# A change to a kernel

A Trainium2 kernel in raw Bass. Each change is traced through the code before it is run; then its result is given, and at the end why.

## The inputs

The reference program's inputs, by name, type and shape:

~~~text
x: float32 [4, 1024, 256]
ctx_768: float32 [4, 77, 192]
L0_attn_wq: float32 [256, 256]
L0_attn_wk: float32 [256, 256]
L0_attn_wv: float32 [256, 256]
L0_attn_wo: float32 [256, 256]
L0_xattn_Wq: float32 [256, 1024]
L0_xattn_Wk: float32 [192, 1024]
L0_xattn_Wv: float32 [192, 1024]
L0_xattn_Wo: float32 [1024, 256]
L0_xattn_bo: float32 [256]
L0_ffn_Wr: float32 [256, 8]
L0_ffn_br: float32 [8]
L0_ffn_W1: float32 [8, 256, 1024]
L0_ffn_b1: float32 [8, 1024]
L0_ffn_W2: float32 [8, 1024, 256]
L0_ffn_b2: float32 [8, 256]
~~~

## The kernel

This version passes the check below. Parts that the changes do not touch are left out, as marked.

~~~python
from contextlib import ExitStack
# ... lines 2 to 7 stand in the diff
ACT = mybir.ActivationFunctionType
AX = mybir.AxisListType.X
P = 128
EPS = 1e-5
NORM_MIN = 64.0
DENOM_MIN = 1e-6
def decoder_layer(nc, x, ctx_in, wq, wk, wv, wo, Wq, Wk, Wv, Wo, bo, Wr, br, W1, b1, W2, b2, out):
    B, N, C = x.shape
    H = 16
    D = C // H
    S = 32
    NK, CE = ctx_in.shape[1:]
    CEH = CE // 2
    INNER = Wq.shape[1]
    E, _, FF = W1.shape
    T = N // P
    CT = C // P
    G = H // 4
    QW = 512
    QH = N // QW
    QUADS = G * QH * T
    HP = H // 2
    FT = FF // P
    NKEY = H * NK
    PT = -(-NKEY // P)
    LAST = NKEY - (PT - 1) * P
    ctx = ExitStack()
    with ctx:
# ... lines 36 to 83 stand in the diff
        std = sb("std", [P, T])
        rstd = sb("rstd", [P, T])
# ... lines 86 to 93 stand in the diff
        xsum = sb("xsum", [P, CT])
        route_s = sb("route_s", [1, E])
        route_m = sb("route_m", [1, 8])
        route_i = sb("route_i", [1, 8], U32)
# ... lines 98 to 116 stand in the diff
            dve_step=1, batch_done=4,
# ... lines 118 to 126 stand in the diff
        def after(eng, name, n):
            assert 0 < n <= PER[name]
            eng.wait_ge(sem[name], n)
        def batch_end(eng):
# ... lines 131 to 140 stand in the diff
            for i, w in enumerate((wq, wk, wv)):
                sp.dma_start(w_nat[:, i], w.rearrange("(c p) i -> p c i", p=P)).then_inc(once["weights"], 16)
            sp.wait_ge(once["setup"], 1)
            for c in range(CT):
                for g in range(G):
                    sp.dma_start(wo_pad[:, c, g, :, 0:D], wo[c * P:(c + 1) * P, g * 4 * D:(g + 1) * 4 * D]
# ... lines 147 to 167 stand in the diff
                sp.dma_start(b1_rows[:, :], b1[bass.ds(e, 1)].rearrange("a (f p) -> (a f) p", p=P)).then_inc(sem["w_in"], 16)
                sp.dma_start(b2_sb[:, :], b2[bass.ds(e, 1)].to_broadcast([P, C])).then_inc(sem["w_in"], 16)
                sp.dma_start(W2_sb, W2[bass.ds(e, 1)].rearrange("a (f p) o -> p (a f) o", p=P)).then_inc(sem["w_in"], 16)
                for half in range(2):
                    t0 = half * T // 2
                    after(sp, "y_res", t0 + T // 2)
                    sp.dma_start(out[bass.ds(b, 1)].rearrange("a (t p) c -> p (a t) c", p=P)[:, t0:t0 + T // 2],
                                 x_res[:, t0:t0 + T // 2, :]).then_inc(sem["stored"], 16)
# ... lines 176 to 183 left out
        def _(pool):
            done = [0]
            def setup(ins):
                done[0] += 1
                ins.then_inc(once["setup"], 1)
                pool.wait_ge(once["setup"], done[0])
            setup(pool.memset(wo_pad, 0.0))
# ... lines 191 to 196 stand in the diff
                                     pattern=[[-S, 4], [0, S]], channel_multiplier=1))
# ... lines 198 to 215 stand in the diff
                for q in range(QUADS):
                    after(pool, "z_out", q + 1)
                    zt = root[:, q % NBUF, 2 * QW:4 * QW]
                    pool.tensor_tensor(zt, zt, zt, ALU.mult).then_inc(sem["z_sq"], 1)
                after(pool, "xhat", 2 * T)
                pool.tensor_tensor(x_res[:, :, :], x_res[:, :, :],
                                   bo_sb[:, None, :].to_broadcast([P, T, C]), ALU.add).then_inc(sem["bo_added"], 1)
# ... lines 223 to 228 left out
        def _(act):
# ... lines 230 to 233 left out
            for i in range(2):
                act.wait_ge(once["wtr"], 4 + i)
                act.activation(woT[:, 2 * i:2 * i + 2, :], PS[:, 3 + i, :].rearrange("p (g o) -> p g o", g=2),
                               ACT.Copy).then_inc(once["wtr_out"], 1)
            for i in range(4):
# ... lines 239 to 244 stand in the diff
                    act.activation(std[:, :], meanvar[:, :, 1], ACT.Sqrt, bias=EPS).then_inc(sem["std"], 1)
                def xT_out(i, t):
                    after(act, "tr", i * T + t + 1)
                    act.activation(xT[:, :, t * P:(t + 1) * P], PS[:, t % 2, 0:C].rearrange("p (c n) -> p c n", c=CT),
                                   ACT.Copy).then_inc(sem["xt"], 1)
                layer_norm_std(0)
                xT_out(0, 0)
                for t in range(T):
# ... lines 253 to 257 left out
                    src = PS[:, 2 + t % 2, :]
# ... lines 259 to 266 stand in the diff
                    after(act, "trq", f + 1)
                    act.activation(qT[:, g, half * 512:(half + 1) * 512], PS[:, f % 2, :], ACT.Copy
                                   ).then_inc(sem["q_ready"], 1)
# ... lines 270 to 281 left out
                for q in range(QUADS):
                    square(q)
# ... lines 284 to 305 stand in the diff
                def p_out(t, i):
                    n = min(4, PT - 4 * i)
# ... lines 308 to 332 left out
                                   bias=b1_sb[:, f // 2:f // 2 + 1]).then_inc(sem["h_out"], 1)
# ... lines 334 to 339 stand in the diff
                    steps[0] += 1
                    ins.then_inc(sem["dve_step"], 1)
                    after(dve, "dve_step", steps[0])
                def tile_stats(src, t):
# ... lines 344 to 359 left out
                after(dve, "x_in", 16)
                for t in range(T - 1):
                    tile_stats(x_raw, t)
                step(tile_stats(x_raw, T - 1))
# ... lines 364 to 396 stand in the diff
                                      ).then_inc(sem["g_ready"], 1)
# ... lines 398 to 409 stand in the diff
                    after(dve, "sc_dve", q + 1)
                    if q >= NBUF:
                        after(dve, "pv", q - NBUF + 1)
# ... lines 413 to 430 stand in the diff
                                      ).then_inc(sem["o_res"], 1)
# ... lines 432 to 456 left out
                for t in range(T):
                    after(dve, "xsc", t + 1)
# ... lines 459 to 466 stand in the diff
                                      pmax[:, t % 2, :].rearrange("p (c h) -> p c h", c=4)[:, :, :, None]
                                      .to_broadcast([P, 4, 4, NK]), ALU.subtract).then_inc(sem["shifted"], 1)
# ... lines 469 to 487 left out
        def _(pe):
# ... lines 489 to 496 left out
            for i in range(2):
                for g in (2 * i, 2 * i + 1):
                    for o in range(CT):
                        last = pe.transpose(PS[:, 3 + i, (g % 2) * C + o * P:(g % 2) * C + (o + 1) * P],
                                            wo_pad[:, o, g].rearrange("p j s -> p (j s)"), ident[:, :])
                last.then_inc(once["wtr"], 1)
            for i in range(4):
                if i == 3:
                    pe.wait_ge(once["wtr_out"], 1)
                for h in (2 * i, 2 * i + 1):
                    for c in range(CT):
# ... lines 508 to 514 stand in the diff
                    if i * T + t >= 2:
                        after(pe, "xt", i * T + t - 1)
                    for c in range(CT):
                        last = pe.transpose(PS[:, t % 2, c * P:(c + 1) * P], x_hat[:, t, c * P:(c + 1) * P], ident[:, :])
                    last.then_inc(sem["tr"], 1)
                transpose_x(0, 0)
                for t in range(T):
# ... lines 522 to 532 left out
                    for c in range(CT):
                        last = pe.matmul(PS[:, 4 + t % 2, 0:C], xT[:, c, t * P:(t + 1) * P], wqkvT[:, c, 2 * C:3 * C],
                                         start=(c == 0), stop=(c == CT - 1))
                    last.then_inc(sem["v"], 1)
                after(pe, "nlow", 1)
                pe.transpose(PS[0:1, 6, 0:P], norm_low[:, :], ident[:, :]).then_inc(sem["nlowT"], 1)
                after(pe, "xt", T)
# ... lines 540 to 593 stand in the diff
                    for j in range(4):
                        mm = pe.matmul(acc[j * S:(j + 1) * S, :], v_aug[:, kt, 4 * g + j, :],
                                       root[:, q % NBUF, j * QW:(j + 1) * QW], start=False, stop=(kt == T - 1),
                                       skip_group_check=True)
                    mm.then_inc(sem["pv"], 1)
# ... lines 599 to 652 stand in the diff
                        after(pe, "o_res", t - 1)
                    for g in range(G):
# ... lines 655 to 661 stand in the diff
                def x_scores(t):
                    if t >= 1:
                        after(pe, "shifted", t)
# ... lines 665 to 671 stand in the diff
                    after(pe, "xnorm", t + 1)
                    for i in range(3):
                        if 3 * t + i >= 2:
                            after(pe, "pt_out", 3 * t + i - 1)
                        for k in range(4 * i, min(4 * i + 4, PT)):
                            n = P if k < PT - 1 else LAST
                            last = pe.transpose(PS[0:n, 4 + (3 * t + i) % 2, (k % 4) * P:(k % 4 + 1) * P],
                                                prob[:, t % 3, k * P:k * P + n], ident[:, :])
# ... lines 680 to 686 stand in the diff
                    for k in range(PT):
                        n = P if k < PT - 1 else LAST
                        last = pe.matmul(PS[:, 6 + t % 2, 0:C], pT[0:n, t % 2, k, :], Nb[0:n, k, :],
# ... lines 690 to 695 stand in the diff
# ... lines 696 to 741 left out
    for i, (shape, dtype) in enumerate(_OUTS):
# ... lines 743 to 747 left out
~~~

## The check

Each version is built for the chip and then run in the instruction-level simulator with its race detector on. The run must end, and the outputs must be finite and agree with the reference within bounds. A version can fail by a data race, a semaphore race, a deadlock, NaN or inf, wrong values, a read of memory that it has not written, or a refusal by the build. The simulator fills memory that was never written with NaN and refuses most reads of bytes that still belong to an earlier tile.

## Change 1, to the kernel above

~~~diff
--- before.py
+++ after.py
@@ -2,6 +2,7 @@
 import concourse.bass as bass
 from concourse import mybir
 F32 = mybir.dt.float32
+BF16 = mybir.dt.bfloat16
 I32 = mybir.dt.int32
 U32 = mybir.dt.uint32
 ALU = mybir.AluOpType
@@ -36,48 +37,60 @@
         def sb(name, shape, dt=F32):
             return ctx.enter_context(nc.sbuf_tensor(name, shape, dt))
         ident = sb("ident", [P, P])
+        ident16 = sb("ident16", [P, P], BF16)
         wqkvT = sb("wqkvT", [P, CT, 3 * C])
         woT = sb("woT", [P, G, C])
-        WqT = sb("WqT", [P, HP, C])
-        Wk_sb = sb("Wk_sb", [CEH, 2, INNER])
-        Wv_sb = sb("Wv_sb", [CEH, 2, INNER])
-        Wo_sb = sb("Wo_sb", [P, HP, C])
         Wr_sb = sb("Wr_sb", [P, CT, E])
         br_sb = sb("br_sb", [1, E])
         bo_sb = sb("bo_sb", [P, C])
         neg_block = sb("neg_block", [P, P])
         den_pick = sb("den_pick", [P, P])
-        row_mask = sb("row_mask", [P, 1])
         x_raw = sb("x_raw", [P, T, C])
         x_res = sb("x_res", [P, T, C])
         x_hat = sb("x_hat", [P, T, C])
         xT = sb("xT", [P, CT, N])
         arena_a = sb("arena_a", [P, T * 2 * H * S])
-        feat = arena_a[:, :].rearrange("p (t h s) -> p t h s", t=T, h=2 * H)
+        feat = arena_a[:, :].rearrange("p (w g t j s) -> p w g t j s", w=2, g=G, t=T, j=4)
         m_w = CT * NKEY
-        Mb = arena_a[:, 0:m_w].rearrange("p (c h k) -> p c h k", c=CT, h=H)
+        Mb = arena_a[:, 0:m_w].rearrange("p (c k) -> p c k", c=CT)
         Nb = arena_a[:, m_w:m_w + PT * C].rearrange("p (i o) -> p i o", i=PT)
         pT = arena_a[:, m_w + PT * C:m_w + PT * C + 2 * PT * P].rearrange("p (b i q) -> p b i q", b=2, i=PT)
         v_aug = sb("v_aug", [P, T, H, S])
+        NF, NS = D + 2, 6
+        KR = NS * NF
         arena_b = sb("arena_b", [P, 2 * G * N])
+        arena_s = sb("arena_s", [P, 7680])
         qT = arena_b[:, 0:G * N].rearrange("p (g n) -> p g n", g=G)
-        kT = arena_b[:, G * N:2 * G * N].rearrange("p (g n) -> p g n", g=G)
+        opT = (arena_b[:, G * N:2 * G * N].bitcast(BF16).rearrange("p (w j n) -> p w j n", w=2, j=4),
+               arena_s[:, 0:G * N].bitcast(BF16).rearrange("p (w j n) -> p w j n", w=2, j=4))
+        n_parts = 2 * T * 4 * KR // 2
+        parts = arena_s[:, G * N:G * N + n_parts].bitcast(BF16).rearrange(
+            "p (w x s f) -> p w x s f", w=2, x=T * 4, s=NS)
+        rest = sb("rest", [P, 2, T * 4, NF])
         hT = arena_b[:, :].rearrange("p (f n) -> p f n", f=FT)
         oT = sb("oT", [P, G, N])
         NBUF = 3
         arena_t = sb("arena_t", [P, NBUF * 4 * QW])
         root = arena_t[:, :].rearrange("p (b j q) -> p b (j q)", b=NBUF, j=4)
         sq = arena_t[:, 0:2 * 2 * C].rearrange("p (b c) -> p b c", b=2)
-        kx = arena_t[:, 0:HP * NK].rearrange("p (h k) -> p h k", h=HP)
-        vx = arena_t[:, HP * NK:2 * HP * NK].rearrange("p (h k) -> p h k", h=HP)
-        n_rows = arena_t[0:NK, 2 * HP * NK:2 * HP * NK + H * C].rearrange("p (h o) -> p h o", h=H)
+        Wq_nat = arena_a[:, 0:CT * INNER].rearrange("p (c i) -> p c i", c=CT)
+        Wk_sb = arena_a[0:CEH, 2048:4096].rearrange("p (c i) -> p c i", c=2)
+        Wv_sb = arena_a[0:CEH, 4096:6144].rearrange("p (c i) -> p c i", c=2)
+        Wo_sb = arena_a[:, 6144:8192].rearrange("p (h o) -> p h o", h=HP)
+        w_nat = arena_b[:, 0:3 * CT * C].rearrange("p (w c i) -> p w c i", w=3, c=CT)
+        wo_pad = arena_b[:, 2048:2048 + CT * G * P].rearrange("p (c g j s) -> p c g j s", c=CT, g=G, j=4)
+        WqT = arena_b[:, 4096:4096 + HP * C].rearrange("p (h c) -> p h c", h=HP)
+        ctxT = arena_b[0:CEH, 6144:6144 + 2 * B * NK].rearrange("p (c b k) -> p c b k", c=2, b=B)
+        ctx_sb = arena_b[0:NK, 3072:3072 + B * CE].rearrange("p (b c) -> p b c", b=B)
+        kx = arena_t[:, 0:HP * B * NK].rearrange("p (h b k) -> p h b k", h=HP, b=B)
+        vx = arena_t[:, HP * B * NK:2 * HP * B * NK].rearrange("p (h b k) -> p h b k", h=HP, b=B)
         prob = arena_t[:, 0:3 * NKEY].rearrange("p (b k) -> p b k", b=3)
         W1_sb = arena_t[:, 0:CT * FF].rearrange("p (c f) -> p c f", c=CT)
         W2_sb = arena_t[:, CT * FF:CT * FF + FT * C].rearrange("p (f o) -> p f o", f=FT)
         Gm = sb("Gm", [P, G, P])
-        norms = sb("norms", [P, T, 2 * H])
-        one_minus = sb("one_minus", [P, T, 2 * H])
-        inv = sb("inv", [P, T, 2 * H])
+        norms = sb("norms", [P, 2, G, T, 4])
+        one_minus = sb("one_minus", [P, 2, G, T, 4])
+        inv = sb("inv", [P, 2, G, T, 4])
         recip_den = sb("recip_den", [P, QW])
         stats = sb("stats", [P, T, 6])
         meanvar = sb("meanvar", [P, T, 2])
@@ -86,8 +99,6 @@
         norm_low = sb("norm_low", [P, 1])
         low1 = sb("low1", [1, 1])
         fast_flag = sb("fast_flag", [1, 1], I32)
-        ctx_sb = sb("ctx_sb", [NK, CE])
-        ctxT = sb("ctxT", [CEH, 2, NK])
         pmax = sb("pmax", [P, 2, H])
         psumr = sb("psumr", [P, 2, H])
         pinv = sb("pinv", [P, 2, H])
@@ -98,19 +109,23 @@
         b1_rows = sb("b1_rows", [FT, P])
         b1_sb = sb("b1_sb", [P, FT])
         b2_sb = sb("b2_sb", [P, C])
-        n_dram = nc.dram_tensor("n_rows_dram", (NKEY, C), F32, kind="Internal").ap()
+        n_dram = nc.dram_tensor("n_rows_dram", (B, NKEY, C), F32, kind="Internal").ap()
+        m_dram = nc.dram_tensor("m_cols_dram", (B, C, NKEY), F32, kind="Internal").ap()
+        n_stage = [oT[0:NK, :, :].rearrange("p g n -> p (g n)").rearrange("p (h o) -> p h o", h=H),
+                   arena_s[0:NK, 0:H * C].rearrange("p (h o) -> p h o", h=H)]
+        m_stage = arena_s[:, 0:B * NKEY].rearrange("p (b h k) -> p b h k", b=B, h=H)
+        SETS = (("n", 0, 0), ("m", 0, 1), ("n", 1, 0), ("m", 1, 1), ("n", 2, 0), ("n", 3, 1))
         PS = ctx.enter_context(nc.psum_tensor("PS", [P, 8, 512], F32))
         PER = dict(
-            x_in=16, ctx_loaded=16, presets=4,
+            x_in=16, presets=4,
             stats=3, std=3, xhat=3 * T, tr=3 * T, xt=3 * T,
             qk=T, v=T, squares=T, qk_out=T, norm=T, v_out=T,
             nlow=1, nlowT=1, flag=1, scaled=2,
-            trq=2 * G, trk=2 * G, q_ready=2 * G, k_ready=2 * G, gmat=G, g_ready=G,
+            trq=2 * G, q_ready=2 * G, gmat=G, g_ready=G, split=G * 4, tr6=8 * G, op_ready=8 * G,
             sc_act=QUADS, sc_dve=QUADS, squared=QUADS, z_out=QUADS, z_sq=QUADS, rooted=QUADS, pv=QUADS,
-            acc_out=G * QH, den=G * QH, rden=G * QH, o_ready=G * QH,
+            acc_out=G * QH, den=G * QH, rden=2 * G * QH, o_ready=G * QH,
             oproj=T, o_res=T,
-            ctx_tr=1, ctx_t=1, kxp=2, vxp=2, kx_out=2, vx_out=2, mprod=8, m_out=8, nprod=HP, n_out=HP,
-            n_stored=16, n_in=32, bo_added=1,
+            mn_in=48, bo_added=1,
             xsc=T, xmax=T, shifted=T, xexp=T, xsum=T, xinv=T, xnorm=T, ptr=3 * T, pt_out=3 * T, xo=T, x_res=T,
             xs=1, rsc=1, route=1, w_in=64, b1_tr=1, b1_out=1, b2_added=1,
             h_prod=2 * FT, h_out=2 * FT, y=T, y_res=T, stored=32,
@@ -118,9 +133,9 @@
         )
         sem = {k: ctx.enter_context(nc.semaphore("s_" + k)) for k in PER}
         once = {k: ctx.enter_context(nc.semaphore("s_" + k)) for k in
-                ("weights", "setup", "wtr", "wtr_out")}
-        SETUP_STEPS = 17
-        PER["dve_step"] = 3 * (T + 2) + 3 + 6 + 3
+                ("weights", "setup", "wtr", "wtr_out", "kvx", "kvx_out", "mn", "m_out", "n_out", "mn_stored")}
+        SETUP_STEPS = 13
+        PER["dve_step"] = 3 * (T + 2) + 3 + 6 + 3 + 5 * G
         go, gone = (ctx.enter_context(nc.semaphore("s_" + k)) for k in ("go", "gone"))
         first, last_sem = sem["x_in"].num, sem["batch_done"].num
         assert last_sem - first == len(sem) - 1
@@ -131,10 +146,7 @@
             eng.drain().then_inc(sem["batch_done"], 1)
             eng.wait_ge(go, 1)
             eng.sem_inc(gone, 1)
-        w_nat = arena_b[:, 0:4 * CT * C].rearrange("p (w c i) -> p w c i", w=4, c=CT)
-        wo_pad = arena_b[:, 4 * CT * C:4 * CT * C + CT * G * P].rearrange("p (c g j s) -> p c g j s", c=CT, g=G, j=4)
-        Wq_nat = arena_a[:, 0:CT * INNER].rearrange("p (c i) -> p c i", c=CT)
-        N_WEIGHT_DMAS = 3 + CT * G + 1 + 2 + 1 + 3
+        N_WEIGHT_DMAS = 3 + CT * G + 1 + 2 + 1 + 3 + 1
         block = ctx.enter_context(nc.Block())
         @block.sync
         def _(sp):
@@ -147,21 +159,34 @@
                                  .rearrange("p (j d) -> p j d", j=4)).then_inc(once["weights"], 16)
             sp.dma_start(Wq_nat, Wq.rearrange("(c p) i -> p c i", p=P)).then_inc(once["weights"], 16)
             for dst, w in ((Wk_sb, Wk), (Wv_sb, Wv)):
-                sp.dma_start(dst[:, :, :], w.rearrange("(c p) i -> p c i", p=CEH)).then_inc(once["weights"], 16)
-            sp.dma_start(Wo_sb[:, :, :], Wo.rearrange("(h p) o -> p h o", p=P)).then_inc(once["weights"], 16)
+                sp.dma_start(dst, w.rearrange("(c p) i -> p c i", p=CEH)).then_inc(once["weights"], 16)
+            sp.dma_start(Wo_sb, Wo.rearrange("(h p) o -> p h o", p=P)).then_inc(once["weights"], 16)
             sp.dma_start(Wr_sb[:, :, :], Wr.rearrange("(c p) e -> p c e", p=P)).then_inc(once["weights"], 16)
             sp.dma_start(br_sb[:, :], br.rearrange("(a e) -> a e", a=1)).then_inc(once["weights"], 16)
             sp.dma_start(bo_sb[:, :], bo.rearrange("(a c) -> a c", a=1).to_broadcast([P, C])).then_inc(once["weights"], 16)
+            sp.dma_start(ctx_sb, ctx_in.rearrange("b k c -> k b c")).then_inc(once["weights"], 16)
+            done_n, done_m = 0, 0
+            for kind, i, st in SETS:
+                if kind == "n":
+                    done_n += H // 2
+                    sp.wait_ge(once["n_out"], done_n)
+                    sp.dma_start(n_dram[i].rearrange("(h k) o -> k h o", h=H), n_stage[st]).then_inc(once["mn_stored"], 16)
+                else:
+                    done_m += H
+                    sp.wait_ge(once["m_out"], done_m)
+                    sp.dma_start(m_dram[:, i * P:(i + 1) * P, :].rearrange("b p k -> p b k"),
+                                 m_stage.rearrange("p b h k -> p b (h k)")).then_inc(once["mn_stored"], 16)
+            sp.wait_ge(once["mn_stored"], 16 * len(SETS))
             with sp.Fori(0, B) as b:
                 sp.dma_start(x_raw[:, :, :], x[bass.ds(b, 1)].rearrange("a (t p) c -> p (a t) c", p=P)
                              ).then_inc(sem["x_in"], 16)
-                sp.dma_start(ctx_sb[:, :], ctx_in[bass.ds(b, 1)].rearrange("a k c -> (a k) c")).then_inc(sem["ctx_loaded"], 16)
-                after(sp, "n_out", HP)
-                sp.dma_start(n_dram.rearrange("(h k) o -> k h o", h=H), n_rows).then_inc(sem["n_stored"], 16)
-                after(sp, "n_stored", 16)
-                sp.dma_start(Nb[:, 0:PT - 1, :], n_dram[0:(PT - 1) * P, :].rearrange("(i p) o -> p i o", p=P)
-                             ).then_inc(sem["n_in"], 16)
-                sp.dma_start(Nb[0:LAST, PT - 1, :], n_dram[(PT - 1) * P:NKEY, :]).then_inc(sem["n_in"], 16)
+                after(sp, "split", 4 * G)
+                after(sp, "gmat", G)
+                sp.dma_start(Mb, m_dram[bass.ds(b, 1)].rearrange("a (c p) k -> p (a c) k", p=P)).then_inc(sem["mn_in"], 16)
+                sp.dma_start(Nb[:, 0:PT - 1, :], n_dram[bass.ds(b, 1), 0:(PT - 1) * P, :]
+                             .rearrange("a (i p) o -> p (a i) o", p=P)).then_inc(sem["mn_in"], 16)
+                sp.dma_start(Nb[0:LAST, PT - 1, :], n_dram[bass.ds(b, 1), (PT - 1) * P:NKEY, :]
+                             .rearrange("a p o -> (a p) o")).then_inc(sem["mn_in"], 16)
                 after(sp, "route", 1)
                 e = sp.value_load(route_i[0:1, 0:1], min_val=0, max_val=E - 1)
                 sp.dma_start(W1_sb, W1[bass.ds(e, 1)].rearrange("a (c p) f -> p (a c) f", p=P)).then_inc(sem["w_in"], 16)
@@ -191,6 +216,7 @@
             setup(pool.memset(ident[:, :], 0.0))
             setup(pool.affine_select(out=ident[:, :], in_=ident[:, :], compare_op=ALU.not_equal, fill=1.0,
                                      base=0, pattern=[[-1, P]], channel_multiplier=1))
+            setup(pool.tensor_copy(ident16[:, :], ident[:, :]))
             setup(pool.memset(den_pick[:, :], 0.0))
             pick = den_pick[:, :].rearrange("p (j m) -> p j m", j=4)
             setup(pool.affine_select(out=pick, in_=pick, compare_op=ALU.not_equal, fill=1.0, base=-D,
@@ -198,18 +224,16 @@
             setup(pool.memset(neg_block[:, :], 0.0))
             for j in range(4):
                 setup(pool.memset(neg_block[j * S:(j + 1) * S, j * S:(j + 1) * S], -1.0))
-            setup(pool.memset(row_mask[:, :], 1.0))
-            for j in range(4):
-                setup(pool.affine_select(out=row_mask[:, :], in_=row_mask[:, :], compare_op=ALU.not_equal, fill=0.0,
-                                         base=-(j * S + D + 2), pattern=[[0, 1]], channel_multiplier=1))
             setup(pool.memset(v_aug[:, :, :, D:S].rearrange("p t h s -> p (t h) s"), 0.0))
             setup(pool.memset(v_aug[:, :, :, D:D + 1].rearrange("p t h s -> p (t h) s"), 1.0))
             assert done[0] == SETUP_STEPS
-            pool.wait_ge(once["wtr_out"], 9)
+            pool.wait_ge(once["m_out"], 2 * H)
+            pool.wait_ge(once["n_out"], B * H // 2)
             with pool.Fori(0, B) as b:
-                presets = ((feat[:, :, :, D + 3:S].rearrange("p t h s -> p (t h) s"), 0.0),
-                           (feat[:, :, :, D + 2:D + 3].rearrange("p t h s -> p (t h) s"), 1.0),
-                           (feat[:, :, 0:H, D + 1:D + 2], 1.0), (feat[:, :, H:2 * H, D:D + 1], 2.0))
+                flat = feat.rearrange("p w g t j s -> p (w g t j) s")
+                half = flat.shape[1] // 2
+                presets = ((flat[:, :, D + 3:S], 0.0), (flat[:, :, D + 2:D + 3], 1.0),
+                           (flat[:, 0:half, D + 1:D + 2], 1.0), (flat[:, half:2 * half, D:D + 1], 2.0))
                 for i, (places, value) in enumerate(presets):
                     pool.memset(places, value).then_inc(sem["presets"], 1)
                     after(pool, "presets", i + 1)
@@ -239,6 +263,28 @@
                 act.wait_ge(once["wtr"], 6 + i)
                 act.activation(WqT[:, 2 * i:2 * i + 2, :], PS[:, (5 + i) % 8, :].rearrange("p (g o) -> p g o", g=2),
                                ACT.Copy).then_inc(once["wtr_out"], 1)
+            for c in range(2):
+                act.wait_ge(once["wtr"], 10 + c)
+                act.activation(ctxT[:, c], PS[0:CEH, 1 + c, 0:B * NK].rearrange("p (b k) -> p b k", b=B), ACT.Copy
+                               ).then_inc(once["wtr_out"], 1)
+            for i in range(2 * HP):
+                act.wait_ge(once["kvx"], i + 1)
+                act.activation((kx, vx)[i // HP][:, i % HP], PS[:, i % 4, 0:B * NK].rearrange("p (b k) -> p b k", b=B),
+                               ACT.Copy).then_inc(once["kvx_out"], 1)
+            at, stored = 0, 0
+            for n, (kind, i, st) in enumerate(SETS):
+                if kind == "m":
+                    at += H
+                    continue
+                if n >= 2:
+                    act.wait_ge(once["mn_stored"], 16 * (n - 1))
+                for k in range(H // 2):
+                    at += 1
+                    act.wait_ge(once["mn"], at)
+                    heads = 4 * (k // 2) + k % 2
+                    act.activation(n_stage[st][:, heads:heads + 3:2, :],
+                                   PS[0:NK, 4 + k % 4, :].rearrange("p (h o) -> p h o", h=2), ACT.Copy
+                                   ).then_inc(once["n_out"], 1)
             with act.Fori(0, B) as b:
                 def layer_norm_std(i):
                     after(act, "stats", i + 1)
@@ -259,8 +305,8 @@
                     act.activation(sq[:, t % 2, :], src, ACT.Square).then_inc(sem["squares"], 1)
                     if t == 0:
                         after(act, "presets", 4)
-                    act.activation(feat[:, t, 0:H, 0:D], src[:, 0:C].rearrange("p (h d) -> p h d", h=H), ACT.Copy)
-                    act.activation(feat[:, t, H:2 * H, 0:D], src[:, C:2 * C].rearrange("p (h d) -> p h d", h=H),
+                    act.activation(feat[:, 0, :, t, :, 0:D], src[:, 0:C].rearrange("p (g j d) -> p g j d", g=G, j=4), ACT.Copy)
+                    act.activation(feat[:, 1, :, t, :, 0:D], src[:, C:2 * C].rearrange("p (g j d) -> p g j d", g=G, j=4),
                                    ACT.Copy, scale=-4.0).then_inc(sem["qk_out"], 1)
                 for f in range(2 * G):
                     half, g = f // G, f % G
@@ -284,22 +330,6 @@
                     if q >= 1:
                         take_root(q - 1)
                 take_root(QUADS - 1)
-                after(act, "ctx_tr", 1)
-                act.activation(ctxT[:, :, :], PS[0:CEH, 0, 0:2 * NK].rearrange("p (c k) -> p c k", c=2), ACT.Copy
-                               ).then_inc(sem["ctx_t"], 1)
-                for i in range(2):
-                    after(act, "kxp", i + 1)
-                    act.activation(kx[:, 4 * i:4 * i + 4, :], PS[:, 1 + i, 0:4 * NK].rearrange("p (h k) -> p h k", h=4),
-                                   ACT.Copy).then_inc(sem["kx_out"], 1)
-                for i in range(2):
-                    after(act, "vxp", i + 1)
-                    act.activation(vx[:, 4 * i:4 * i + 4, :], PS[:, 3 + i, 0:4 * NK].rearrange("p (h k) -> p h k", h=4),
-                                   ACT.Copy).then_inc(sem["vx_out"], 1)
-                for i in range(HP):
-                    after(act, "nprod", i + 1)
-                    act.activation(n_rows[:, 4 * (i // 2) + i % 2:4 * (i // 2) + i % 2 + 3:2, :],
-                                   PS[0:NK, 2 * (i // 2 % 2) + i % 2, :].rearrange("p (h o) -> p h o", h=2), ACT.Copy
-                                   ).then_inc(sem["n_out"], 1)
                 layer_norm_std(1)
                 for t in range(T):
                     xT_out(1, t)
@@ -334,6 +364,18 @@
                 batch_end(act)
         @block.vector
         def _(dve):
+            at = 0
+            for n, (kind, i, st) in enumerate(SETS):
+                if kind == "n":
+                    at += H // 2
+                    continue
+                if n >= 2:
+                    dve.wait_ge(once["mn_stored"], 16 * (n - 1))
+                for k in range(H):
+                    at += 1
+                    dve.wait_ge(once["mn"], at)
+                    dve.tensor_scalar(m_stage[:, :, k, :], PS[:, k % 4, 0:B * NK].rearrange("p (b k) -> p b k", b=B),
+                                      float(INNER // H) ** -0.5, None, ALU.mult).then_inc(once["m_out"], 1)
             with dve.Fori(0, B) as b:
                 steps = [0]
                 def step(ins):
@@ -364,33 +406,67 @@
                 layer_norm(0, x_raw)
                 for t in range(T):
                     after(dve, "squares", t + 1)
-                    dve.tensor_reduce(norms[:, t, :], sq[:, t % 2, :].rearrange("p (h d) -> p h d", d=D), AX, ALU.add
+                    dve.tensor_reduce(norms[:, :, :, t, :].rearrange("p w g j -> p (w g) j"),
+                                      sq[:, t % 2, :].rearrange("p (h j d) -> p h j d", j=4, d=D), AX, ALU.add
                                       ).then_inc(sem["norm"], 1)
                     after(dve, "v", t + 1)
                     dve.tensor_copy(v_aug[:, t, :, 0:D], PS[:, 4 + t % 2, 0:C].rearrange("p (h d) -> p h d", h=H)
                                     ).then_inc(sem["v_out"], 1)
                 after(dve, "norm", T)
-                dve.tensor_reduce(norm_low[:, :], norms[:, :, :].rearrange("p t h -> p (t h)"), AX, ALU.min
+                norms_flat, om_flat, inv_flat = (a[:, :, :, :, :].rearrange("p w g t j -> p (w g t j)")
+                                                 for a in (norms, one_minus, inv))
+                half_n = T * H
+                flat = feat.rearrange("p w g t j s -> p (w g t j) s")
+                dve.tensor_reduce(norm_low[:, :], norms_flat, AX, ALU.min
                                   ).then_inc(sem["nlow"], 1)
-                step(dve.tensor_scalar(one_minus[:, :, :], norms[:, :, :], -1.0, 1.0, ALU.mult, ALU.add))
-                step(dve.reciprocal(inv[:, :, :], one_minus[:, :, :]))
+                step(dve.tensor_scalar(om_flat, norms_flat, -1.0, 1.0, ALU.mult, ALU.add))
+                step(dve.reciprocal(inv_flat, om_flat))
                 after(dve, "presets", 4)
-                dve.tensor_copy(feat[:, :, 0:H, D], norms[:, :, 0:H])
-                step(dve.tensor_scalar(feat[:, :, H:2 * H, D + 1], norms[:, :, H:2 * H], 2.0, None, ALU.mult))
+                dve.tensor_copy(flat[:, 0:half_n, D], norms_flat[:, 0:half_n])
+                step(dve.tensor_scalar(flat[:, half_n:2 * half_n, D + 1], norms_flat[:, half_n:2 * half_n], 2.0, None, ALU.mult))
                 after(dve, "nlowT", 1)
                 step(dve.tensor_reduce(low1[:, :], PS[0:1, 6, 0:P], AX, ALU.min))
                 dve.tensor_scalar(fast_flag[:, :], low1[:, :], NORM_MIN, None, ALU.is_ge).then_inc(sem["flag"], 1)
                 after(dve, "qk_out", T)
-                for half in range(2):
-                    part = feat[:, half * T // 2:(half + 1) * T // 2, :, 0:D + 2].rearrange("p t h s -> p (t h) s")
-                    r = inv[:, half * T // 2:(half + 1) * T // 2, :].rearrange("p t h -> p (t h)")
-                    dve.tensor_tensor(part, part, r[:, :, None].to_broadcast([P, T // 2 * 2 * H, D + 2]), ALU.mult
-                                      ).then_inc(sem["scaled"], 1)
-                for f in range(2 * G):
-                    half, g = f // G, f % G
-                    after(dve, "trk", f + 1)
-                    dve.tensor_scalar(kT[:, g, half * 512:(half + 1) * 512], PS[:, 2 + f % 2, :], row_mask[:, 0:1],
-                                      None, ALU.mult).then_inc(sem["k_ready"], 1)
+                for w in range(2):
+                    part = flat[:, w * half_n:(w + 1) * half_n, 0:NF]
+                    dve.tensor_tensor(part, part, inv_flat[:, w * half_n:(w + 1) * half_n, None]
+                                      .to_broadcast([P, half_n, NF]), ALU.mult).then_inc(sem["scaled"], 1)
+                after(dve, "scaled", 2)
+                def group(g):
+                    return feat[:, :, g, :, :, 0:NF].rearrange("p w t j s -> p w (t j) s")
+                def high_q(g):
+                    f = group(g)[:, 0]
+                    dve.tensor_copy(parts[:, 0, :, 0:4:3, :], f[:, :, None, :].to_broadcast([P, T * 4, 2, NF])
+                                    ).then_inc(sem["dve_step"], 1)
+                    dve.tensor_copy(parts[:, 0, :, 5, :], f).then_inc(sem["dve_step"], 1)
+                    steps[0] += 2
+                def high_k(g):
+                    f = group(g)[:, 1]
+                    step(dve.tensor_copy(parts[:, 1, :, 0:3, :], f[:, :, None, :].to_broadcast([P, T * 4, 3, NF])))
+                def less_high(g):
+                    step(dve.tensor_tensor(rest[:, :, :, :], group(g), parts[:, :, :, 0, :], ALU.subtract))
+                def middle(g):
+                    dve.tensor_copy(parts[:, 0, :, 1:5:3, :], rest[:, 0, :, None, :].to_broadcast([P, T * 4, 2, NF])
+                                    ).then_inc(sem["split"], 1)
+                    dve.tensor_copy(parts[:, 1, :, 3:5, :], rest[:, 1, :, None, :].to_broadcast([P, T * 4, 2, NF])
+                                    ).then_inc(sem["split"], 1)
+                    after(dve, "split", 4 * g + 2)
+                def low(g):
+                    for w, m, l in ((0, 1, 2), (1, 3, 5)):
+                        dve.tensor_tensor(parts[:, w, :, l, :], rest[:, w], parts[:, w, :, m, :], ALU.subtract
+                                          ).then_inc(sem["split"], 1)
+                def operand_out(g, e):
+                    after(dve, "tr6", 8 * g + e + 1)
+                    dve.tensor_copy(opT[g % 2][0:KR, e // 4, e % 4, :], PS[0:KR, 7, :].bitcast(BF16)
+                                    ).then_inc(sem["op_ready"], 1)
+                high_q(0)
+                high_k(0)
+                less_high(0)
+                middle(0)
+                low(0)
+                for e in range(8):
+                    operand_out(0, e)
                 for g in range(G):
                     after(dve, "gmat", g + 1)
                     dve.tensor_tensor(Gm[:, g, :], PS[:, 4 + g % 2, 0:P], neg_block[:, :], ALU.mult
@@ -398,12 +474,15 @@
                 def acc_out(i):
                     g, qh = i // QH, i % QH
                     after(dve, "pv", T * (i + 1))
-                    dve.tensor_copy(oT[:, g, qh * QW:(qh + 1) * QW], PS[:, 6 + i % 2, :]).then_inc(sem["acc_out"], 1)
+                    dve.tensor_copy(oT[:, g, qh * QW:(qh + 1) * QW], PS[:, 6, :]).then_inc(sem["acc_out"], 1)
+                def recip(i, part):
+                    if part == 0:
+                        after(dve, "den", i + 1)
+                    cols = slice(part * QW // 2, (part + 1) * QW // 2)
+                    dve.reciprocal(recip_den[:, cols], PS[:, 7, cols]).then_inc(sem["rden"], 1)
                 def normalise(i):
                     g, qh = i // QH, i % QH
-                    after(dve, "den", i + 1)
-                    dve.reciprocal(recip_den[:, :], PS[:, 6 + i % 2, :]).then_inc(sem["rden"], 1)
-                    after(dve, "rden", i + 1)
+                    after(dve, "rden", 2 * i + 2)
                     part = oT[:, g, qh * QW:(qh + 1) * QW]
                     dve.tensor_tensor(part, part, recip_den[:, :], ALU.mult).then_inc(sem["o_ready"], 1)
                 for q in range(QUADS):
@@ -413,18 +492,29 @@
                     dve.tensor_scalar(root[:, q % NBUF, 2 * QW:4 * QW],
                                       PS[:, 4:6, :].rearrange("p j q -> p (j q)"), 0.0, 1.0, ALU.max, ALU.add
                                       ).then_inc(sem["z_out"], 1)
-                    if q >= T and q % T == 3:
+                    at, g = q % (QH * T), q // (QH * T)
+                    prev = g * QH - 2
+                    if q >= T and q % T == 1:
                         acc_out(q // T - 1)
-                    if q >= T and q % T == 5:
-                        normalise(q // T - 1)
-                acc_out(G * QH - 1)
-                normalise(G * QH - 1)
-                for i in range(8):
-                    c, odd, hh = i // 4, i // 2 % 2, i % 2
-                    after(dve, "mprod", i + 1)
-                    dve.tensor_scalar(Mb[:, c, 8 * hh + odd:8 * hh + odd + 7:2, :],
-                                      PS[:, i, 0:4 * NK].rearrange("p (h k) -> p h k", h=4),
-                                      float(INNER // H) ** -0.5, None, ALU.mult).then_inc(sem["m_out"], 1)
+                    if g:
+                        if at in (0, 1):
+                            recip(prev, at)
+                        if at in (3, 4):
+                            recip(prev + 1, at - 3)
+                        if at in (2, 5):
+                            normalise(prev + (at == 5))
+                    if g + 1 < G:
+                        for when, make in ((2, high_q), (5, high_k), (6, less_high), (7, middle), (7, low)):
+                            if at == when:
+                                make(g + 1)
+                        if at >= 8:
+                            operand_out(g + 1, at - 8)
+                for i in (G * QH - 2, G * QH - 1):
+                    if i % 2:
+                        acc_out(i)
+                    recip(i, 0)
+                    recip(i, 1)
+                    normalise(i)
                 for t in range(T):
                     after(dve, "oproj", t + 1)
                     dve.tensor_tensor(x_res[:, t, :], PS[:, 4 + t % 2, 0:C], x_raw[:, t, :], ALU.add
@@ -459,8 +549,6 @@
                     dve.tensor_reduce(pmax[:, t % 2, :].rearrange("p (c h) -> p c h", c=4), sc(t), AX, ALU.max
                                       ).then_inc(sem["xmax"], 1)
                     after(dve, "xmax", t + 1)
-                    if t == 0:
-                        after(dve, "n_stored", 16)
                     if t >= 3:
                         after(dve, "ptr", 3 * (t - 2))
                     dve.tensor_tensor(prob[:, t % 3, :].rearrange("p (c h k) -> p c h k", c=4, h=4), sc(t),
@@ -508,7 +596,47 @@
                         last = pe.transpose(PS[:, (5 + i) % 8, (h % 2) * C + c * P:(h % 2) * C + (c + 1) * P],
                                             Wq_nat[:, c, h * P:(h + 1) * P], ident[:, :])
                 last.then_inc(once["wtr"], 1)
-            pe.wait_ge(once["wtr_out"], 9)
+            pe.wait_ge(once["wtr_out"], 3)
+            for c in range(2):
+                for b in range(B):
+                    last = pe.transpose(PS[0:CEH, 1 + c, b * NK:(b + 1) * NK], ctx_sb[:, b, c * CEH:(c + 1) * CEH],
+                                        ident[0:NK, 0:NK])
+                last.then_inc(once["wtr"], 1)
+            pe.wait_ge(once["wtr_out"], 11)
+            for i in range(2 * HP):
+                if i >= 4:
+                    pe.wait_ge(once["kvx_out"], i - 3)
+                w, hp = (Wk_sb, Wv_sb)[i // HP], i % HP
+                for c in range(2):
+                    last = pe.matmul(PS[:, i % 4, 0:B * NK], w[:, c, hp * P:(hp + 1) * P],
+                                     ctxT[:, c].rearrange("p b k -> p (b k)"), start=(c == 0), stop=(c == 1))
+                last.then_inc(once["kvx"], 1)
+            pe.wait_ge(once["kvx_out"], 2 * HP)
+            n_done, m_done = 0, 0
+            for kind, i, st in SETS:
+                if kind == "n":
+                    for k in range(H // 2):
+                        if n_done >= 4:
+                            pe.wait_ge(once["n_out"], n_done - 3)
+                        odd = k % 2
+                        for h in range(2):
+                            hp = 2 * (k // 2) + h
+                            last = pe.matmul(PS[0:NK, 4 + k % 4, h * C:(h + 1) * C],
+                                             vx[64 * odd:64 * odd + 64, hp, i, :], Wo_sb[64 * odd:64 * odd + 64, hp, :],
+                                             start=True, stop=True)
+                        last.then_inc(once["mn"], 1)
+                        n_done += 1
+                else:
+                    for h in range(H):
+                        if m_done >= 4:
+                            pe.wait_ge(once["m_out"], m_done - 3)
+                        odd = h % 2
+                        pe.matmul(PS[:, h % 4, 0:B * NK], WqT[64 * odd:64 * odd + 64, h // 2, i * P:(i + 1) * P],
+                                  kx[64 * odd:64 * odd + 64, h // 2].rearrange("p b k -> p (b k)"),
+                                  start=True, stop=True).then_inc(once["mn"], 1)
+                        m_done += 1
+            pe.wait_ge(once["m_out"], 2 * H)
+            pe.wait_ge(once["n_out"], B * H // 2)
             with pe.Fori(0, B) as b:
                 def transpose_x(i, t):
                     after(pe, "xhat", i * T + t + 1)
@@ -540,54 +668,62 @@
                 after(pe, "qk_out", T)
                 for f in range(2 * G):
                     half, g = f // G, f % G
-                    if g == 0:
-                        after(pe, "scaled", half + 1)
+                    if f == 0:
+                        after(pe, "scaled", 1)
                     if f >= 2:
                         after(pe, "q_ready", f - 1)
                     for i in range(T // 2):
                         last = pe.transpose(PS[:, f % 2, i * P:(i + 1) * P],
-                                            feat[:, half * T // 2 + i, 4 * g:4 * g + 4, :].rearrange("p h s -> p (h s)"),
-                                            ident[:, :])
+                                            feat[:, 0, g, half * T // 2 + i].rearrange("p j s -> p (j s)"), ident[:, :])
                     last.then_inc(sem["trq"], 1)
-                    if f >= 2:
-                        after(pe, "k_ready", f - 1)
-                    for i in range(T // 2):
-                        last = pe.transpose(PS[:, 2 + f % 2, i * P:(i + 1) * P],
-                                            feat[:, half * T // 2 + i, H + 4 * g:H + 4 * g + 4, :]
-                                            .rearrange("p h s -> p (h s)"), ident[:, :])
-                    last.then_inc(sem["trk"], 1)
                 after(pe, "v_out", T)
+                after(pe, "scaled", 2)
                 for g in range(G):
                     if g >= 2:
                         after(pe, "g_ready", g - 1)
                     for t in range(T):
                         last = pe.matmul(PS[:, 4 + g % 2, 0:P],
-                                         feat[:, t, H + 4 * g:H + 4 * g + 4, :].rearrange("p h s -> p (h s)"),
+                                         feat[:, 1, g, t].rearrange("p j s -> p (j s)"),
                                          v_aug[:, t, 4 * g:4 * g + 4, :].rearrange("p h s -> p (h s)"),
                                          start=(t == 0), stop=(t == T - 1))
                     last.then_inc(sem["gmat"], 1)
+                def turn_operand(g, e):
+                    if e == 0:
+                        after(pe, "split", 4 * g + 4)
+                    if g or e:
+                        after(pe, "op_ready", 8 * g + e)
+                    if g > 1 and e == 0:
+                        after(pe, "rden", 4 * (g - 1))
+                    for t in range(T):
+                        last = pe.transpose(PS[0:KR, 7, :].bitcast(BF16)[:, t * P:(t + 1) * P],
+                                            parts[:, e // 4, 4 * t + e % 4].rearrange("p s f -> p (s f)"), ident16[:, :])
+                    last.then_inc(sem["tr6"], 1)
+                after(pe, "flag", 1)
+                for e in range(8):
+                    turn_operand(0, e)
                 after(pe, "q_ready", 2 * G)
-                after(pe, "k_ready", 2 * G)
                 after(pe, "g_ready", G)
                 def scores(q):
                     g, qh, kt = q // (QH * T), q // T % QH, q % T
                     if q >= 2:
                         after(pe, "squared", q - 1)
+                    if q % (QH * T) == 0:
+                        after(pe, "op_ready", 8 * (g + 1))
                     for j in range(4):
                         if j == 2 and q >= 1:
                             after(pe, "z_out", q)
                         bank = 2 * (q % 2) + j if j < 2 else 2 + j
-                        mm = pe.matmul(PS[:, bank, :], kT[j * S:(j + 1) * S, g, kt * P:(kt + 1) * P],
-                                       qT[j * S:(j + 1) * S, g, qh * QW:(qh + 1) * QW], start=True, stop=True)
+                        mm = pe.matmul(PS[:, bank, :], opT[g % 2][0:KR, 1, j, kt * P:(kt + 1) * P],
+                                       opT[g % 2][0:KR, 0, j, qh * QW:(qh + 1) * QW], start=True, stop=True)
                         if j % 2:
                             mm.then_inc(sem["sc_act" if j == 1 else "sc_dve"], 1)
                 def weigh(q):
                     g, qh, kt = q // (QH * T), q // T % QH, q % T
                     i = q // T
-                    acc = PS[:, 6 + i % 2, :]
+                    acc = PS[:, 6, :]
                     if kt == 0:
-                        if i >= 2:
-                            after(pe, "rden", i - 1)
+                        if i >= 1:
+                            after(pe, "acc_out", i)
                         pe.matmul(acc, Gm[:, g, :], qT[:, g, qh * QW:(qh + 1) * QW], start=True, stop=False,
                                   skip_group_check=True)
                     after(pe, "rooted", q + 1)
@@ -599,54 +735,25 @@
                 def denominators(i):
                     g, qh = i // QH, i % QH
                     after(pe, "acc_out", i + 1)
-                    pe.matmul(PS[:, 6 + i % 2, :], den_pick[:, :], oT[:, g, qh * QW:(qh + 1) * QW],
+                    if i:
+                        after(pe, "rden", 2 * i)
+                    after(pe, "op_ready", 8 * min(G, i // QH + 2))
+                    pe.matmul(PS[:, 7, :], den_pick[:, :], oT[:, g, qh * QW:(qh + 1) * QW],
                               start=True, stop=True).then_inc(sem["den"], 1)
                 for q in range(QUADS + 2):
                     if q < QUADS:
                         scores(q)
                     if q >= 2:
                         weigh(q - 2)
-                    if q > T and q % T == 4:
-                        denominators(q // T - 1)
+                    at, gq = q % (QH * T), q // (QH * T)
+                    if 0 < gq < G and at in (0, 3):
+                        denominators(gq * QH - 2 + (at == 3))
+                    if gq + 1 < G and at >= 8:
+                        turn_operand(gq + 1, at - 8)
+                denominators(G * QH - 2)
                 denominators(G * QH - 1)
                 after(pe, "squared", QUADS)
-                after(pe, "ctx_loaded", 16)
-                for c in range(2):
-                    last = pe.transpose(PS[0:CEH, 0, c * NK:(c + 1) * NK], ctx_sb[:, c * CEH:(c + 1) * CEH],
-                                        ident[0:NK, 0:NK])
-                last.then_inc(sem["ctx_tr"], 1)
-                after(pe, "ctx_t", 1)
                 after(pe, "z_out", QUADS)
-                for w, bank0, name in ((Wk_sb, 1, "kxp"), (Wv_sb, 3, "vxp")):
-                    for i in range(2):
-                        for h in range(4):
-                            for c in range(2):
-                                last = pe.matmul(PS[:, bank0 + i, h * NK:(h + 1) * NK],
-                                                 w[:, c, (4 * i + h) * P:(4 * i + h + 1) * P], ctxT[:, c, :],
-                                                 start=(c == 0), stop=(c == 1))
-                        last.then_inc(sem[name], 1)
-                after(pe, "kx_out", 2)
-                after(pe, "vx_out", 2)
-                after(pe, "rden", G * QH)
-                for i in range(8):
-                    c, odd, hh = i // 4, i // 2 % 2, i % 2
-                    for h in range(4):
-                        hp = 4 * hh + h
-                        last = pe.matmul(PS[:, i, h * NK:(h + 1) * NK],
-                                         WqT[64 * odd:64 * odd + 64, hp, c * P:(c + 1) * P],
-                                         kx[64 * odd:64 * odd + 64, hp, :], start=True, stop=True)
-                    last.then_inc(sem["mprod"], 1)
-                after(pe, "m_out", 8)
-                for i in range(HP):
-                    odd, bank = i % 2, 2 * (i // 2 % 2) + i % 2
-                    if i >= 4:
-                        after(pe, "n_out", i - 3)
-                    for h in range(2):
-                        hp = 2 * (i // 2) + h
-                        last = pe.matmul(PS[0:NK, bank, h * C:(h + 1) * C],
-                                         vx[64 * odd:64 * odd + 64, hp, :], Wo_sb[64 * odd:64 * odd + 64, hp, :],
-                                         start=True, stop=True)
-                    last.then_inc(sem["nprod"], 1)
                 after(pe, "o_ready", G * QH)
                 for t in range(T):
                     if t >= 2:
@@ -655,7 +762,6 @@
                         last = pe.matmul(PS[:, 4 + t % 2, 0:C], oT[:, g, t * P:(t + 1) * P], woT[:, g, :],
                                          start=(g == 0), stop=(g == G - 1))
                     last.then_inc(sem["oproj"], 1)
-                after(pe, "n_out", HP)
                 for t in range(T):
                     transpose_x(1, t)
                 after(pe, "xt", 2 * T)
@@ -665,7 +771,7 @@
                     for i in range(4):
                         for c in range(CT):
                             last = pe.matmul(PS[:, i, 0:4 * NK], xT[:, c, t * P:(t + 1) * P],
-                                             Mb[:, c, 4 * i:4 * i + 4, :].rearrange("p h k -> p (h k)"),
+                                             Mb[:, c, 4 * i * NK:4 * (i + 1) * NK],
                                              start=(c == 0), stop=(c == CT - 1))
                     last.then_inc(sem["xsc"], 1)
                 def x_turn(t):
@@ -680,7 +786,7 @@
                         last.then_inc(sem["ptr"], 1)
                 def x_weigh(t):
                     if t == 0:
-                        after(pe, "n_in", 32)
+                        after(pe, "mn_in", 48)
                     after(pe, "pt_out", 3 * t + 3)
                     if t >= 2:
                         after(pe, "x_res", t - 1)
@@ -690,6 +796,8 @@
                                          start=(k == 0), stop=(k == PT - 1))
                     last.then_inc(sem["xo"], 1)
                 after(pe, "o_res", T)
+                after(pe, "mn_in", 48)
+                after(pe, "o_ready", G * QH)
                 for t in range(T + 1):
                     if t < T:
                         x_scores(t)
~~~

### Trace

1. Hunks in order.
- Constants and buffers: `BF16`; `ident16`; `arena_s` [P, 7680]; `opT`, `parts`, `rest`. Weight views move into `arena_a`/`arena_b`, and `kx`/`vx` are batched over B. `row_mask`, `kT` and `n_rows` go.
- DRAM and semaphores: `m_dram`, `n_stage`, `m_stage`, `SETS`. `PER` gains `split`, `tr6`, `op_ready`, `mn_in`; `rden` doubles. `once` gains `kvx`, `kvx_out`, `mn`, `m_out`, `n_out`, `mn_stored`.
- SP: a context load, six stores, and per batch three loads gated by `split` and `gmat`.
- Pool: `ident16`, no row mask, presets over a new `feat` order.
- ACT: context and kv evacuations, N staging, new `feat` writes.
- DVE: M staging, bf16 splitting, `operand_out`, halved reciprocals, a new interleave.
- PE: set products before the loop, q-only transposes, `turn_operand` in bank 7, K=108 scores, accumulator in bank 6, denominators in bank 7.

2. Sizes. `H = 16` gives G=4. QW=512 over `QH` halves matches N=1024, T=8; C=256, D=16, QUADS=64. NF=18 and KR=108. `opT[1]` takes 4096 words of `arena_s` and `parts` takes 2·8·4·108/2 = 3456, ending at 7552 ≤ 7680. The bank 7 view holds 2 KiB, or 1024 bf16, and T·P = 1024. The weight views in `arena_a` end at 8192, its length.

3. Setup counts. The row mask removes five steps and `ident16` adds one: 17 − 5 + 1 = 13, as declared. `wtr_out` goes from 9 to 11 with two context evacuations. Context transposes use banks 1 and 2 after `pe.wait_ge(once["wtr_out"], 3)`. Part of that earlier evacuation is left out, but the following waits for 4+i and 6+i agree with three before them.

4. Set products. N uses banks 4 to 7 and waits `n_out, n_done - 3`; M uses banks 0 to 3 and waits `m_out, m_done - 3`. Totals are 4·8 = 32 and 2·16 = 32, matching the final waits. Head order: `hp = 2 * (k // 2) + h` with odd = k%2 gives heads 4(k//2)+k%2 and that plus 2, the slice ACT writes.

5. Can staging be overwritten early? ACT on set 2 waits `mn_stored` ≥ 16, intended to mean set 0 is stored. SP issues set 1's store after `m_out` 16 without waiting for set 0's. Both stores increment `mn_stored`, so the 16 may mix increments of the two. The Trainium skill's DMA page states that with two DMAs in flight on one semaphore a partial threshold can pass before the earlier one has landed. This is a real weakness (also at 32, 48 and 64). Whether the detector objects depends on how it models one queue's increments, so it is a possible fault, not a settled one. The last wait, 96, is full and safe.

6. Batch start. Pool writes `feat` presets only after `m_out` 32 and `n_out` 32, so the weights in `arena_a` have been read. Writes to `arena_s` on DVE follow `x_in`, whose load SP issues after all 96 store increments.

7. New `feat` order. ACT writes `feat[:, 0, :, t, :, 0:D]` and `feat[:, 1, ...]`, and DVE scales half w=0 and then w=1. PE's q transposes wait `scaled` 1, and the G products wait `scaled` 2. Columns D+2 stay unscaled since NF = D+2. Both halves are covered.

8. Splitting. q parts: high in 0, 3, 5; middle in 1, 4; low in 2. k parts: high in 0 to 2; middle in 3, 4; low in 5. The six products pair correctly. `high_q` adds two to `dve_step` without waiting, but `high_k`'s `step` waits on a count including them. `middle` waits `split` 4g+2 before `low`. Only four steps per group are used against the 5·G allowance; the printed `after` asserts only an upper bound.

9. The first operands across engines. DVE's program after `scaled` is: `high_q(0)`, `high_k(0)`, `less_high(0)`, `middle(0)`, `low(0)`, then `for e in range(8): operand_out(0, e)`, and only afterwards `for g in range(G): after(dve, "gmat", g + 1)` with the write to `Gm` that increments `g_ready`. `operand_out(0, 0)` begins with `after(dve, "tr6", 8 * g + e + 1)`, so `tr6` ≥ 1.

10. Who raises `tr6`? Only `turn_operand` on PE: `last.then_inc(sem["tr6"], 1)`. Its first call is in `for e in range(8): turn_operand(0, e)`, after PE's G loop. Does PE get through that loop without DVE reaching its `Gm` loop?
- g=0: bank 4, no wait, `gmat` = 1.
- g=1: bank 5, no wait, `gmat` = 2.
- g=2: `if g >= 2: after(pe, "g_ready", g - 1)` requires `g_ready` ≥ 1.
`g_ready` is still 0, because DVE stands at `tr6` ≥ 1.

11. Can another line break the circle? The only printed increment of `g_ready` is the `Gm` multiply on DVE, behind all eight `operand_out` calls. PE cannot skip ahead to `turn_operand`: its waits are in its own instruction stream. In the old code the corresponding DVE wait was `trk`, which PE raised before its G loop; the new `tr6` producer stands after it. So PE waits for DVE and DVE waits for PE, in the first batch, whatever the timing. ACT then stops at `sc_act`, and SP at `split` 16.

12. The main loop, briefly. `turn_operand(g+1, 0)` waits `split` 4(g+1)+4, done at position 7, and `rden` 4g, done at position 4. Denominators at positions 0 and 3 find `acc_out` 2g−1 and 2g from q%8 == 1. Bank 7 is thus handed back and forth under semaphores, and the tail for i = 6, 7 unwinds in order. `Mb`/`Nb` loads wait `split` 16 and `gmat` 4, after all `feat` reads, and consumers wait the full `mn_in` 48. No further circle appears there.

13. Weighing. Two faults stand. The shared `mn_stored` thresholds come earlier in time but depend on the detector's treatment of one queue. The circle between `g_ready` ≥ 1 on PE and `tr6` ≥ 1 on DVE holds on every schedule. The forecast is that the run never ends: deadlock, with a semaphore race as the lesser possibility.

Verdict before the run: it deadlocks (chance of passing: 3 in 100).

### Result

The version was refused by the build.

~~~text
AssertionError: ran out of SBUF while allocating tensor b2_sb (dt.float32[128, 256]); need 1024B, have 64B (base=229280, top=229344)
  line 853, in kernel: decoder_layer(nc, *args)
  line 111, in decoder_layer: b2_sb = sb("b2_sb", [P, C])
  line 38, in sb: return ctx.enter_context(nc.sbuf_tensor(name, shape, dt))
~~~

## Trying a fix

The message says `b2_sb`, the last printed SBUF tensor, needs 1024 bytes per partition and finds 64: 960 too few. The change adds `arena_s` (30720), `rest` (4608) and `ident16` (256). The four weight tensors it moves into arenas free 32768; the freed context tensors and `row_mask` do not cover the rest. `arena_s` sets it off. Its unused 512 bytes are too few for a repair; `inv` takes 1024 and, in the printed lines, `one_minus` is read only by the reciprocal that fills `inv`, so one buffer can serve both.

Two faults lie behind the refusal. `operand_out(0, e)` stands before the `Gm` loop: the circle of steps 9 to 11. Unordered stores share `mn_stored` (step 5); here each is made to wait until its predecessor has landed.

~~~diff
--- before.py
+++ after.py
@@ -91,5 +91,5 @@
         norms = sb("norms", [P, 2, G, T, 4])
         one_minus = sb("one_minus", [P, 2, G, T, 4])
-        inv = sb("inv", [P, 2, G, T, 4])
+        inv = one_minus
         recip_den = sb("recip_den", [P, QW])
         stats = sb("stats", [P, T, 6])
@@ -167,5 +167,5 @@
             sp.dma_start(ctx_sb, ctx_in.rearrange("b k c -> k b c")).then_inc(once["weights"], 16)
             done_n, done_m = 0, 0
-            for kind, i, st in SETS:
+            for n, (kind, i, st) in enumerate(SETS):
                 if kind == "n":
                     done_n += H // 2
@@ -177,5 +177,5 @@
                     sp.dma_start(m_dram[:, i * P:(i + 1) * P, :].rearrange("b p k -> p b k"),
                                  m_stage.rearrange("p b h k -> p b (h k)")).then_inc(once["mn_stored"], 16)
-            sp.wait_ge(once["mn_stored"], 16 * len(SETS))
+                sp.wait_ge(once["mn_stored"], 16 * (n + 1))
             with sp.Fori(0, B) as b:
                 sp.dma_start(x_raw[:, :, :], x[bass.ds(b, 1)].rearrange("a (t p) c -> p (a t) c", p=P)
@@ -466,10 +466,10 @@
                 middle(0)
                 low(0)
-                for e in range(8):
-                    operand_out(0, e)
                 for g in range(G):
                     after(dve, "gmat", g + 1)
                     dve.tensor_tensor(Gm[:, g, :], PS[:, 4 + g % 2, 0:P], neg_block[:, :], ALU.mult
                                       ).then_inc(sem["g_ready"], 1)
+                for e in range(8):
+                    operand_out(0, e)
                 def acc_out(i):
                     g, qh = i // QH, i % QH
~~~

Sharing frees 1024 bytes, so `b2_sb` fits with 64 to spare; the reciprocal runs in place after a waited step. `Gm` now precedes `operand_out`, so `g_ready` rises before PE needs it and `tr6` follows. Each staging store starts after the previous one's 16 increments, which orders the shared count. The remaining risk is a use of `one_minus` in a left-out line, or a race or value fault that the refusal hid. Passing is somewhat more likely than not. Chance of passing: 66 in 100.

The patched version failed with a data race.

~~~text
RaceCondition: Single-core race (core 0)
WRITE(recip_den) without proper synchronization with prior op READ(recip_den) which is DVE instruction #142, but this WRITE is only synchronized with DVE instructions through #141.
Prior Instruction I-1346 : DVE TensorTensor wait:S[s_rden]>=2 out=[dt.float32@oT_set:[[4096, 128], [1, 512]]] in=[dt.float32@oT_set:[[4096, 128], [1, 512]], dt.float32@recip_den_set:[[512, 128], [1, 512]]] op=AluOpType.mult  update:S[s_o_ready]++1
Current Instruction I-1353 : DVE Reciprocal wait:S[s_den]>=2 out=[dt.float32@recip_den_set:[[512, 128], [1, 256]]] in=[dt.float32@PS_set+3584:[[4096, 128], [1, 256]]]  update:S[s_rden]++1
~~~

### A second try, on top of the first

The first try's faults are gone: the version builds and gets past the circle in the first batch. A fault that the refusal hid now shows. DVE's `Reciprocal` writes 256 columns of `recip_den`, while `TensorTensor` (#142) is its prior reader; DVE is only synchronised through #141. At position 2 of group 1 `normalise(0)` reads `recip_den`; at position 3 `recip(1, 0)` overwrites its first half. The wait `s_den` >= 2 orders the PE product, not that read. The change set it off with positions 2 and 3 as neighbours. The repair must cover the last read. `recip` serves the loop and the tail: before part 0 it can wait for `o_ready` i, raised by `normalise(i - 1)`.

~~~diff
--- before.py
+++ after.py
@@ -479,4 +479,6 @@
                     if part == 0:
                         after(dve, "den", i + 1)
+                        if i:
+                            after(dve, "o_ready", i)
                     cols = slice(part * QW // 2, (part + 1) * QW // 2)
                     dve.reciprocal(recip_den[:, cols], PS[:, 7, cols]).then_inc(sem["rden"], 1)
~~~

The wait counts increments that DVE has already issued, so it cannot close a circle, and i stays within the count of 8. Part 1 follows part 0 on the same engine and is covered. Rewrites of `rest`, `parts` and `opT` are ordered through PE by `split` and `tr6`, so the same slip is not seen there. A fault in the later groups, the cross attention or the second batch could still show. Passing is likely. Chance of passing: 77 in 100.

The patched version passed the check.

The run confirms the whole patch by the check, not each hunk alone and not on a chip: the shared buffer fits, the circle is open, and the `o_ready` wait orders the rewrite of `recip_den`. It cures these faults. What it gives up is small: staging stores no longer overlap one another, and the values of `one_minus` are lost after the reciprocal.

## Why change 1 failed

The rule is capacity: the Trainium skill's SBUF page leaves about 208 KiB (224 − 16 KiB) per partition after the DMA-descriptor scratch, and the buffers with `b2_sb`, unpadded, come to 213556 + 16E bytes. Before the change they fitted.

The second rule is the check's: a rewrite must be ordered after the last read, also within DVE. Before the change, at least two further positions of the loop lay between a read of `recip_den` and the next reciprocal, and `z_out` and `sc_dve` ordered the two.

On a chip. The build refuses this version, so no program exists and nothing reaches a chip.

The trace in hindsight. Step 2 went wrong. It checked that `parts` ends "at 7552 ≤ 7680" and that the views fit their arenas, but never added the arenas themselves. The `sb(...)` lines are all printed, the shapes follow from the 512-column views, and the unpadded sum exceeds the usable bytes whatever E is.

Steps 9 to 11 describe a real circle in the printed order, but it was not run as such: the build stopped first. Step 5's shared `mn_stored` thresholds were not run either. The patched version has neither: the `Gm` loop comes first, and each store waits for the one before it.

Step 12 followed bank 7 through its semaphores but not `recip_den`, which the halved reciprocals rewrite soon after `normalise` reads it; the first try's run showed that race. Step 13 ranked only faults of the run and left out refusal by the build.

To carry over. When a change adds or enlarges SBUF buffers, add every allocation in bytes per partition, with the 16 KiB DMA-descriptor scratch, before tracing semaphores. Checking that views fit inside an arena says nothing about whether the arena fits. When a change moves the uses of a buffer closer together, check each reused buffer for a wait that covers its last read.
